# A change to a kernel

A Trainium2 kernel in raw Bass. Each change is traced through the code before it is run; then its result is given, and at the end why.

## The inputs

From the reference program:

~~~python
kernel_name = 'mk_adj_resnorm_d2_adj_r2_4db42d'
_drawn_inputs = setup_inputs
def setup_inputs(seed: int=0):
    np.random.seed(seed)
    _w = jnp.asarray
    def _rec_inputs():
        import jax
        import jax.numpy as jnp
        _gk = jax.random.key(seed)
        x = -0.0002928 + 1 * jax.random.normal(jax.random.fold_in(_gk, 1), (4096, 256), jnp.float32)
        _w = (1.0 + jnp.arange(4096, dtype=jnp.float32)) ** (-0.5)
        _w = _w / _w.mean()
        _pij = jnp.clip(0.00195312 * _w[:, None] * _w[None, :], 0.0, 1.0)
        _a = jax.random.uniform(jax.random.fold_in(_gk, 2), (4096, 4096)) < _pij
        adj = _a.astype(jnp.int32)
        return (x, adj)
    x, adj = _rec_inputs()
    def _L0_gnn_setup():
        import jax, jax.numpy as jnp
        import numpy as np
        EPS = 1e-08
        key = jax.random.key(seed)
        k1, k2, k3 = jax.random.split(key, 3)
        N, IN_DIM, OUT_DIM = (4096, 256, 256)
        h = jax.random.normal(k1, (N, IN_DIM), dtype=jnp.float32)
        adj = jax.random.randint(k2, (N, N), 0, 2, dtype=jnp.int32)
        W = jax.random.normal(k3, (OUT_DIM, IN_DIM), dtype=jnp.float32) * (1.0 / np.sqrt(IN_DIM))
        return {'h': h, 'adj': adj, 'W': W}
    _L0_gnn_all = _L0_gnn_setup()
    _L0_gnn_in = {k: v for k, v in _L0_gnn_all.items() if k in ('W',)}
    del _L0_gnn_all
    def _L1_gnn_setup():
        import jax, jax.numpy as jnp
        import numpy as np
        N, D_IN, D_OUT = (4096, 256, 256)
        key = jax.random.key(seed)
        ks = jax.random.split(key, 8)
        scale_in = 1.0 / np.sqrt(D_IN)
        scale_cat = 1.0 / np.sqrt(2 * D_OUT)
        return {'x': jax.random.normal(ks[0], (N, D_IN), dtype=jnp.float32), 'adj': jax.random.randint(ks[1], (N, N), 0, 2, dtype=jnp.int32), 'W_self': jax.random.uniform(ks[2], (D_IN, D_OUT), jnp.float32, -scale_in, scale_in), 'b_self': jax.random.uniform(ks[3], (D_OUT,), jnp.float32, -scale_in, scale_in), 'W_nb': jax.random.uniform(ks[4], (D_IN, D_OUT), jnp.float32, -scale_in, scale_in), 'b_nb': jax.random.uniform(ks[5], (D_OUT,), jnp.float32, -scale_in, scale_in), 'W_comb': jax.random.uniform(ks[6], (2 * D_OUT, D_OUT), jnp.float32, -scale_cat, scale_cat), 'b_comb': jax.random.uniform(ks[7], (D_OUT,), jnp.float32, -scale_cat, scale_cat)}
    _L1_gnn_all = _L1_gnn_setup()
    _L1_gnn_in = {k: v for k, v in _L1_gnn_all.items() if k in ('W_self', 'b_self', 'W_nb', 'b_nb', 'W_comb', 'b_comb')}
    del _L1_gnn_all
    return {'x': x, 'adj': adj, 'L0_gnn_W': _L0_gnn_in['W'], 'L1_gnn_W_self': _L1_gnn_in['W_self'], 'L1_gnn_b_self': _L1_gnn_in['b_self'], 'L1_gnn_W_nb': _L1_gnn_in['W_nb'], 'L1_gnn_b_nb': _L1_gnn_in['b_nb'], 'L1_gnn_W_comb': _L1_gnn_in['W_comb'], 'L1_gnn_b_comb': _L1_gnn_in['b_comb']}
def setup_inputs(seed=0):
    import zlib
    import numpy as np
    out = dict(_drawn_inputs(seed))
    spreads = {}
    factors = {'L1_gnn_b_self': 6.225, 'L1_gnn_b_nb': 5.271, 'L1_gnn_b_comb': 3.169}
    for name, (base, spread) in spreads.items():
        noise = np.random.default_rng([zlib.crc32(name.encode()), seed]).standard_normal(out[name].shape)
        drawn = base * np.exp(spread * noise) if base else spread * noise
        out[name] = jnp.asarray(drawn.astype(out[name].dtype))
    for name, factor in factors.items():
        out[name] = (out[name] * factor).astype(out[name].dtype)
    return out
~~~

## The kernel

This version passes the check below. Parts that the changes do not touch are left out, as marked.

~~~python
from contextlib import ExitStack
import concourse.bass as bass
from concourse import mybir
F32, F16, F8, I32, U8 = (mybir.dt.float32, mybir.dt.float16, mybir.dt.float8e4, mybir.dt.int32,
                          mybir.dt.uint8)
ALU = mybir.AluOpType
ACT = mybir.ActivationFunctionType
AX = mybir.AxisListType
P = 128
N, D = 4096, 256
KD = D // P
NB = N // P
GB = 4
G = NB // GB
GW = GB * P
# ... lines 16 to 22 left out
AUG = D + 2
# ... lines 24 to 27 left out
FEAT_RANGE = 16384.0
NORM_SCALE = 2048.0
# ... lines 30 to 35 stand in the diff
        engine.wait_ge(semaphore, value)
def wait_apart(engine, semaphore, value, passed):
    wait(engine, semaphore, value)
# ... lines 39 to 43 left out
class Steps:
    def __init__(self, engine, semaphore, base):
        self.engine, self.semaphore, self.base, self.count = engine, semaphore, base, 0
    def step(self, instruction):
        instruction.then_inc(self.semaphore, 1)
        self.count += 1
        return self.base + self.count
    def join(self, value):
# ... lines 52 to 57 stand in the diff
    xT_v = xT.rearrange("(k p) i -> p k i", p=P)
    x_v = x.rearrange("(g q p) d -> g p q d", q=GB, p=P)
    out_v = out.rearrange("(b p) d -> b p d", p=P)
    adjT_v = adjT.rearrange("(c s p) i -> c p s i", s=GB, p=P)
    adj_diag_v = bass.AP(adjT.tensor, 0, [[N + 1, P], [P * (N + 1), NB]])
    ctx = ExitStack()
    with ctx:
        def sb(name, shape, dt):
            return ctx.enter_context(nc.sbuf_tensor(name, shape, dt))
        def sem(name):
            return ctx.enter_context(nc.semaphore(name))
        big = sb("big", [P, G, GB * (AUG + D) // 2], F32)
        big16 = big[:, :, :].bitcast(F16)
        def wh_of(g):
            return partial_of(g)[:, :, 0:D]
# ... lines 73 to 82 left out
        unitT_hi = sb("unitT_hi", [P, KD, N], F16)
        unitT_lo = sb("unitT_lo", [P, KD, N], F16)
        feat = sb("feat", [P, G, GB * (AUG + D)], F16)
        def feat_hi_of(g):
# ... lines 87 to 98 stand in the diff
        prob_lo = sb("prob_lo", [P, GB, GW], F16)
        adj_sb = sb("adj_sb", [P, 4, 2 * GW], I32)
        mask = sb("mask", [P, 4, 2 * GW], F8)
        mgroup = sb("mgroup", [P, 2, NB * GW], F8)
        setup_w = mgroup[:, 0, :].bitcast(F32)
        w_selfT_sb = setup_w[:, 0:KD * D].rearrange("p (k n) -> p k n", k=KD)
        w_nbT_sb = setup_w[:, KD * D:2 * KD * D].rearrange("p (k n) -> p k n", k=KD)
        w_comb_sb = setup_w[:, 2 * KD * D:4 * KD * D].rearrange("p (k n) -> p k n", k=2 * KD)
        early_x1T = mgroup[:, 1, :].bitcast(F16).rearrange("p (g h k i) -> p g h k i", g=EARLY, h=2, k=KD)
# ... lines 108 to 111 left out
        bias_col = sb("bias_col", [P, 2 * KD], F32)
        agg_rows = sb("agg_rows", [P, 2 * D], F32)
        bias_wide = agg_rows[:, :].rearrange("p (k m) -> p k m", k=2 * KD)
        bias_comb = sb("bias_comb", [1, D], F32)
        bias_bc = sb("bias_bc", [P, D], F32)
        ident = sb("ident", [P, P], F32)
        ident16 = sb("ident16", [P, P], F16)
        ones = sb("ones", [P, P], F32)
# ... lines 120 to 122 left out
        mixw = rows
# ... lines 124 to 132 left out
        norm = sb("norm", [P, NB], F32)
        norm_row = sb("norm_row", [NB, P], F32)
        adj_diag = sb("adj_diag", [P, NB], I32)
# ... lines 136 to 144 left out
        extremes = sb("extremes", [P, 2], F32)
        scale_row = sb("scale_row", [1, 4], F32)
        scales = sb("scales", [P, 2], F32)
# ... lines 148 to 154 left out
        deg = sb("deg", [P, GB], F32)
        rdeg = sb("rdeg", [P, GB], F32)
# ... lines 157 to 164 stand in the diff
            return ps[:, 2 + u, 0:width]
        def attn_ps(q, width):
            return ps[:, 4 + q, 0:width]
        def z_ps(slot, half):
            return ps[:, 2 * (1 - slot) + half, :]
        def own_ps(b):
            return ps[:, b % 2, 0:D]
        def agg_ps(q, width):
            return ps[:, 4 + q, 0:width]
# ... lines 174 to 181 left out
        setup_loaded = sem("setup_loaded")
        diag_loaded = sem("diag_loaded")
# ... lines 184 to 188 left out
        wh_copied = sem("wh_copied")
        pool_step = sem("pool_step")
        norm_ready = sem("norm_ready")
# ... lines 192 to 204 stand in the diff
        mix_extremes_ready = sem("mix_extremes_ready")
        mix_extremes_stored = sem("mix_extremes_stored")
        mix_extremes_loaded = sem("mix_extremes_loaded")
        mixw_ready = sem("mixw_ready")
        scale_row_ready = sem("scale_row_ready")
        scales_done = sem("scales_done")
        scales_ready = sem("scales_ready")
# ... lines 212 to 247 left out
        dve_step = sem("dve_step")
# ... lines 249 to 257 left out
        def _(sync):
            def load_xT(g):
                sync.dma_start(xT_sb[:, g % 4], xT_v[:, :, g * GW:(g + 1) * GW]).then_inc(xT_loaded[g % 4], 16)
# ... lines 261 to 265 left out
            def load_direct(a, b, m, slot):
                sync.dma_start(adj_sb[:, slot, :].rearrange("p (s i) -> p s i", s=2),
                               adjT_v[b, :, 2 * m:2 * m + 2, a * GW:(a + 1) * GW]).then_inc(adj_loaded[slot], 16)
            def load_turned(a, b, h, slot):
                sync.dma_start(adj_sb[:, slot, :].rearrange("p (s i) -> p s i", s=GB),
                               adjT_v[a, :, :, bass.ds(b * GW + h * HW, HW)]).then_inc(adj_loaded[slot], 16)
            def load_unit(a, b, m, slot):
                if m % 2 == 0:
                    load_direct(a, b, m // 2, slot)
                else:
                    load_turned(a, b, m // 2, slot)
            def store_direct(a, b, m, slot):
                sync.dma_start(mask_spill[a, :, bass.ds(b * GB + 2 * m, 2), :],
                               mask[:, slot, :].bitcast(U8).rearrange("p (s i) -> p s i", s=2)).then_inc(mask_stored[slot], 16)
# ... lines 280 to 300 stand in the diff
            def load_norms(a):
                sync.dma_start(norm_bc[:, a % 2, :], norm_row_dram[a * GB:(a + 1) * GB, :].rearrange("b p -> (b p)").partition_broadcast(P)).then_inc(norm_bc_loaded, 16)
            load_norms(0)
            def diagonal(a):
                t0, _, u0 = tiles_before(a)
                for m in range(2):
                    slot = (u0 + m) % 4
# ... lines 308 to 312 left out
            def pair(a, b, last):
                t0, u0 = tiles_before(a)[0] + GB, tiles_before(a)[2] + 2
                for m in range(4):
                    slot = (u0 + m) % 4
                    wait_apart(sync, prob_ready, (b - a - 1) * STEP_TILES + (t0 + 2 * m + 2), sync_passed)
                    if not last:
                        load_unit(a, b + 1, m, slot)
                    elif m < 2:
                        load_direct(a + 1, a + 1, m, slot)
                    elif a + 2 < G:
                        load_unit(a + 1, a + 2, m - 2, slot)
                    wait_apart(sync, mask_ready, (b - a - 1) * 4 + (u0 + m + 1), sync_passed)
                    if m % 2 == 0:
                        store_direct(a, b, m // 2, slot)
                    else:
                        store_turned(a, b, m // 2, slot)
            def load_mgroup(ig, slot):
                sync.dma_start(mgroup[:, slot, :].bitcast(U8), mask_spill[ig].rearrange("p b i -> p (b i)")).then_inc(mgroup_loaded[slot], 16)
            def store_x1(a):
                sync.wait_ge(x1_ready, (a + 1) * GB)
                wait(sync, x1h_stored, 16 * 2 * a)
# ... lines 334 to 343 left out
            for a in range(G):
                if a + 1 < G:
# ... lines 346 to 353 stand in the diff
                if a == G - 1:
                    sync.wait_ge(score_done, G * NB)
                    for g in range(EARLY, G - 2):
                        load_x1T(g)
                wait(sync, summed_ready, a * GB)
# ... lines 359 to 371 left out
            for i in range(4):
                sync.wait_ge(mask_stored[i], 16 * (G * NB // 2 // 4))
# ... lines 374 to 388 left out
        def _(pool):
# ... lines 390 to 401 left out
            def norms(g):
# ... lines 403 to 408 left out
                pool.tensor_tensor(norm[:, cols], nsq[:, cols], rnorm[:, cols], ALU.mult).then_inc(pool_step, 1)
                pool.wait_ge(pool_step, g * 3 + 3)
                pool.tensor_tensor(unit_mul[:, cols], rnorm[:, cols], unit_scale[:, :], ALU.mult).then_inc(norm_ready, 1)
# ... lines 412 to 426 left out
        def _(act):
            def squares(g):
                act.wait_ge(wh_copied, g + 1)
                wait(act, nsq_ready, g)
                for b in range(GB):
# ... lines 432 to 445 stand in the diff
            squares(1)
            unit_heads(0)
            def setup_out(n, to, bank, width):
                act.wait_ge(setup_done, n + 1)
                act.wait_ge(nsq_ready, G)
                act.activation(to, ps[:, bank, 0:width], ACT.Copy).then_inc(setup_copied, 1)
            for g in range(1, G):
# ... lines 453 to 463 stand in the diff
                with act.If(eps_matters == 1):
                    wait_apart(act, score_damped, f + 1, act_passed)
                wait_apart(act, score_done, t + 1, act_passed)
                wait(act, prob_ready, t - since + 1)
                act.activation(expo[:, r, first:], score_ps(r)[:, first:], ACT.Exp,
                               scale=1.0 / (UNIT_SCALE * UNIT_SCALE)).then_inc(exp_ready, 1)
            def heads(t, s):
                act.wait_ge(prob_ready, t + 1)
                wait(act, attn_done, t - GB + 1)
                act.activation(prob_hi[:, s, :], prob[:, s, :], ACT.Copy, scale=PROB_SCALE).then_inc(prob_hi_ready, 1)
            def unit_mask(u_slot, s, stored):
                wait_apart(act, mask_stored[u_slot], stored, act_passed)
                act.activation(mask[:, u_slot, :], prob[:, s:s + 2, :].rearrange("p r i -> p (r i)"), ACT.Sign,
                               saturate=False).then_inc(mask_ready, 1)
# ... lines 478 to 488 stand in the diff
                        unit_mask(u % 4, j - 1, 16 * (u // 4))
            def pair(a, b):
                t0, f0, u0 = (first + more for first, more in zip(tiles_before(a), (GB, GB, 2)))
                n = b - a - 1
                tile = lambda j: n * STEP_TILES + (t0 + j)
                act.wait_ge(mirror_done, (a + 1) * (GB - 1))
                exponentials(tile(0), n * GB + f0, 0, GB)
                exponentials(tile(1), n * GB + (f0 + 1), 1, GB)
                for j in range(STEP_TILES):
                    if j == 2:
                        exponentials(tile(4), n * GB + (f0 + 2), 2, GB + 2)
                    heads(tile(j), j % GB)
                    if j == 3:
                        exponentials(tile(5), n * GB + (f0 + 3), 3, GB + 2)
                    if j % 2:
                        m = j // 2
                        unit_mask((u0 + m) % 4, (j - 1) % GB, n * 16 + 16 * ((u0 + m) // 4))
# ... lines 506 to 517 left out
            def value_heads(g):
                for u in range(2):
                    act.wait_ge(z_done, 2 * g + u + 1)
                    act.activation(z_hi_of(g)[:, 2 * u:2 * u + 2, 0:D], z_ps(g % 2, u).rearrange("p (b d) -> p b d", b=2),
                                   ACT.Copy, scale=VALUE_SCALE).then_inc(z_hi_ready, 1)
            def x1_head(a, q):
                act.wait_ge(rows_ready, a * GB + q + 1)
                act.activation(x1_hi_of(a)[:, q, :], x1_of(a)[:, q, :], ACT.Copy, scale=NORM_SCALE).then_inc(x1_hi_ready, 1)
# ... lines 526 to 539 left out
        def _(dve):
            def widen_biases():
                dve.wait_ge(setup_loaded, 16 * 6)
                dve.wait_ge(ones_ready, 2)
                for k in range(2 * KD):
                    ins = dve.tensor_scalar(bias_wide[:, k, :], ones[:, :], bias_col[:, k:k + 1], None, ALU.mult)
                ins.then_inc(bias_wide_ready, 1)
            def copy_wh(g):
                dve.wait_ge(wh_done, g + 1)
                dve.tensor_copy(wh_of(g), ps[:, 2 * (g % 2):2 * (g % 2) + 2, :].rearrange("p a (b d) -> p (a b) d", d=D)).then_inc(wh_copied, 1)
            def unit_tails(g):
# ... lines 551 to 590 stand in the diff
                dve.wait_ge(feat_hi_step, g + 1)
# ... lines 592 to 598 stand in the diff
                chain.join(chain.step(dve.tensor_scalar(diag_b[:, :], nsq[:, :], COS_EPS, None, ALU.add)))
                chain.join(chain.step(dve.reciprocal(diag_w[:, :], diag_b[:, :])))
                dve.tensor_tensor(diag_a[:, :], nsq[:, :], diag_w[:, :], ALU.mult).then_inc(diag_arg_ready, 1)
                dve.wait_ge(diag_loaded, 16)
                chain.join(chain.step(dve.tensor_scalar(diag_b[:, :], adj_diag[:, :], 0.0, -PROB_SCALE, ALU.is_gt, ALU.mult)))
                dve.wait_ge(diag_exp_ready, 1)
                chain.join(chain.step(dve.scalar_tensor_tensor(out=diag_w[:, :], in0=diag_b[:, :], scalar=PROB_SCALE,
                                                               in1=diag_e[:, :], op0=ALU.add, op1=ALU.mult)))
# ... lines 607 to 609 left out
            def weight_extreme(e, op):
                dve.wait_ge(setup_copied, 2)
                dve.tensor_reduce(mix_extremes[:, e:e + 1], mixw[:, :, :].rearrange("p k n -> p (k n)"), AX.X, op).then_inc(mix_extremes_ready, 1)
# ... lines 613 to 622 left out
            def split_weights(part):
                ks = slice(part * KD, (part + 1) * KD)
                chain.join(chain.step(dve.tensor_scalar(mixw_hi[:, ks, :], mixw[:, ks, :], mix_scales[:, 0:1], None, ALU.mult)))
                dve.scalar_tensor_tensor(out=mixw_lo[:, ks, :], in0=mixw[:, ks, :], scalar=mix_scales[:, 0:1],
                                         in1=mixw_hi[:, ks, :], op0=ALU.mult, op1=ALU.subtract).then_inc(mixw_ready, 1)
# ... lines 628 to 649 left out
            def mask_diagonal(a, t, f, j, u, u_slot, loaded):
                adj = adj_sb[:, u_slot, (j % 2) * GW:(j % 2 + 1) * GW]
                first = j * P
# ... lines 653 to 656 left out
                ins = dve.scalar_tensor_tensor(out=prob[:, j, first:], in0=adj[:, first:], scalar=0.0,
                                               in1=expo[:, j, first:], op0=ALU.is_gt, op1=ALU.mult)
                if j:
                    dve.wait_ge(mirror_done, a * (GB - 1) + j)
                    ins = dve.scalar_tensor_tensor(out=prob[:, j, 0:first], in0=adj[:, 0:first], scalar=0.0,
# ... lines 662 to 675 left out
            def turned_out(a, b, h, t):
                wait_apart(dve, attn_done, t + 1, dve_passed)
                for u in range(2):
                    to = partial_of(b)[:, 2 * h + u, :]
                    if a == 0:
                        ins = dve.scalar_tensor_tensor(out=to, in0=to, scalar=own_w[:, bass.ds(b * GB + 2 * h + u, 1)],
                                                       in1=turned_ps(u, D + 1), op0=ALU.mult, op1=ALU.add)
                    else:
                        ins = dve.tensor_tensor(to, to, turned_ps(u, D + 1), ALU.add)
                    ins.then_inc(turned_copied, 1)
            def attention_out(a, t):
                dve.wait_ge(attn_done, t + 1)
                for q in range(GB):
                    if a == 0:
                        ins = dve.scalar_tensor_tensor(out=summed[:, q, 0:D + 1], in0=partial_of(0)[:, q, :], scalar=own_w[:, q:q + 1],
                                                       in1=attn_ps(q, D + 1), op0=ALU.mult, op1=ALU.add)
                    else:
                        ins = dve.tensor_tensor(summed[:, q, 0:D + 1], partial_of(a)[:, q, :], attn_ps(q, D + 1), ALU.add)
# ... lines 694 to 707 left out
            def normalised(a, q):
# ... lines 709 to 712 left out
                dve.tensor_scalar(x1_of(a)[:, q, :], summed[:, q, 0:D], meanvar[:, q, 0:1],
                                  rstd[:, q:q + 1], ALU.subtract, ALU.mult).then_inc(rows_ready, 1)
            def split_x1(a, q):
# ... lines 716 to 720 left out
                dve.scalar_tensor_tensor(out=x1_lo_of(a)[:, q, :], in0=x1_of(a)[:, q, :], scalar=NORM_SCALE,
                                         in1=x1_hi_of(a)[:, q, :], op0=ALU.mult, op1=ALU.subtract).then_inc(x1_ready, 1)
# ... lines 723 to 734 left out
            def diagonal(a, between):
                t0, f0, u0 = tiles_before(a)
                for j in range(GB):
                    u = u0 + j // 2
                    if j == GB - 1 and a:
# ... lines 740 to 753 stand in the diff
                if a == 0:
                    split_features(b)
                for j in range(STEP_TILES):
                    u = u0 + j // 2
                    loaded = n * 16 + 16 * (u // 4 + 1)
                    if j == 3 and not first:
                        turned_out(a, b - 1, 1, tile(-1))
                    if j == 7:
                        turned_out(a, b, 0, tile(3))
                    if j in DIRECT:
                        r = DIRECT[j]
                        if j != 4:
                            damping(a, b * GB + r, tile(j), n * GB + (f0 + r), r)
                        mask_direct(tile(j), n * GB + (f0 + r), r, j % GB, n * 4 + u, u % 4, loaded)
                    else:
                        mask_turned(tile(j), j % GB, n * 4 + u, u % 4, loaded)
                    if j:
# ... lines 771 to 776 stand in the diff
                            between.pop(0)()
                tails(tile(STEP_TILES - 1), GB - 1)
            def value_tails(g):
                for u in range(2):
                    dve.wait_ge(z_hi_ready, 2 * g + u + 1)
                    dve.scalar_tensor_tensor(out=z_lo_of(g)[:, 2 * u:2 * u + 2, :], in0=z_ps(g % 2, u).rearrange("p (b d) -> p b d", b=2),
                                             scalar=VALUE_SCALE, in1=z_hi_of(g)[:, 2 * u:2 * u + 2, 0:D],
                                             op0=ALU.mult, op1=ALU.subtract).then_inc(z_ready, 1)
            between = []
            for a in range(G):
                diagonal(a, between)
# ... lines 788 to 798 stand in the diff
                if a < G - 1:
                    pair(a, G - 1, a == G - 2, between)
                for n, piece in enumerate(between):
# ... lines 802 to 806 left out
                between = norm_work(a)
# ... lines 808 to 814 left out
            def own_out(b):
                dve.wait_ge(own_done, b + 1)
                if b < GB:
                    dve.wait_ge(rows_ready, NB)
                else:
                    dve.wait_ge(y_ready, b - GB + 1)
                dve.scalar_tensor_tensor(out=summed[:, b % GB, 0:D], in0=own_ps(b), scalar=mix_scales[:, 2:3],
                                         in1=bias_bc[:, :], op0=ALU.mult, op1=ALU.add).then_inc(own_ready, 1)
            def block_out(b):
# ... lines 824 to 826 left out
                dve.tensor_scalar(deg[:, q:q + 1], agg_ps(q, D + 1)[:, D:D + 1], ones[:, 0:1], mix_scales[:, 3:4],
                                  ALU.max, ALU.mult).then_inc(deg_step, 1)
# ... lines 829 to 839 left out
            def finish(b):
                q = b % GB
                dve.wait_ge(rstd_ready, NB + b + 1)
                wait(dve, y_stored[q], b // GB * 16)
                dve.tensor_scalar(rows[:, q, :], summed[:, q, 0:D], meanvar[:, q, 0:1], rstd[:, q:q + 1],
                                  ALU.subtract, ALU.mult).then_inc(y_ready, 1)
            dve.wait_ge(setup_copied, 3)
# ... lines 847 to 855 left out
        def _(pe):
            def project(g):
                if g:
                    pe.wait_ge(xT_loaded[g % 4], 16 * (g // 4 + (1 if g % 4 else 0)))
                wait(pe, wh_copied, g - 1)
                for b in range(GB):
                    if g == 0:
                        pe.wait_ge(x0_loaded[b], 16)
                    for k in range(KD):
# ... lines 865 to 888 stand in the diff
                tgt = slice(a * GW + first, (a + 1) * GW)
                to = score_ps(j)[:, first:]
                for k in range(KD):
                    pe.matmul(to, unitT_hi[:, k, src], unitT_lo[:, k, tgt], start=(k == 0), stop=False)
                    pe.matmul(to, unitT_hi[:, k, src], unitT_hi[:, k, tgt], start=False, stop=False)
                    ins = pe.matmul(to, unitT_lo[:, k, src], unitT_hi[:, k, tgt], start=False, stop=(k == KD - 1))
                ins.then_inc(score_done, 1)
            def mirror(a, j):
                if j:
                    pe.wait_ge(exp_ready, tiles_before(a)[1] + j + 1)
# ... lines 899 to 936 stand in the diff
                wait(pe, prob_ready, t - 1)
                for s in range(2):
                    for u in range(2):
                        ins = pe.transpose(score_ps(j)[:, (2 * s + u) * P:(2 * s + u + 1) * P],
                                           expo[:, 2 * h + u, (2 * qp + s) * P:(2 * qp + s + 1) * P], ident[:, :])
                ins.then_inc(score_done, 1)
            def add_up(acc, s, cols, g, r, start, stop):
                pe.matmul(acc(D + 1), prob_hi[:, s, cols], feat_hi_of(g)[:, r, 0:D + 1], start=start, stop=False)
                pe.matmul(acc(D), prob_hi[:, s, cols], feat_lo_of(g)[:, r, :], start=False, stop=False)
                return pe.matmul(acc(D + 1), prob_lo[:, s, cols], feat_hi_of(g)[:, r, 0:D + 1], start=False, stop=stop)
            def attend_direct(a, g, r, t, s, start, stop):
                pe.wait_ge(prob_lo_ready, t + 1)
                for q in range(GB):
                    if start:
                        wait(pe, attn_copied, (a - 1) * GB + q + 1)
                    ins = add_up(lambda w: attn_ps(q, w), s, slice(q * P, (q + 1) * P), g, r, start, stop)
                ins.then_inc(attn_done, 1)
            def attend_turned(a, t, s, qp, copied):
                pe.wait_ge(prob_lo_ready, t + 1)
                if qp == 0:
                    wait(pe, turned_copied, copied)
                for r in range(2):
                    for u in range(2):
                        ins = add_up(lambda w: turned_ps(u, w), s, slice((2 * r + u) * P, (2 * r + u + 1) * P),
                                     a, 2 * qp + r, qp == 0 and r == 0, qp == 1 and r == 1)
                ins.then_inc(attn_done, 1)
            def front(a, b, j):
# ... lines 964 to 971 left out
                if j in DIRECT:
                    direct_scores(a, b * GB + DIRECT[j], t, j)
# ... lines 974 to 976 left out
            def ahead(a, b, j, last):
                size = GB if b is None else STEP_TILES
                if j + AHEAD < size:
                    front(a, b, j + AHEAD)
# ... lines 981 to 986 stand in the diff
                    front(a, b + 1, j + AHEAD - size)
                else:
                    front(a + 1, None, j + AHEAD - size)
            def diagonal(a):
# ... lines 991 to 996 left out
            def pair(a, b, last):
                t0 = tiles_before(a)[0] + GB
                halves = 2 * sum(G - 1 - k for k in range(a))
                n = b - a - 1
                if a == 0:
# ... lines 1002 to 1007 stand in the diff
                    if j in DIRECT:
                        attend_direct(a, b, DIRECT[j], t, j % GB, False, last and j == 5)
                    else:
                        h, qp = TURNED[j]
                        attend_turned(a, t, j % GB, qp, n * 4 + 2 * (halves + h))
            front(0, None, 2)
# ... lines 1014 to 1022 stand in the diff
            pe.wait_ge(prob_ready, G * NB)
            pe.wait_ge(turned_copied, G * (G - 1) * 2)
            pe.wait_ge(mixw_ready, 2)
            def combined(to, hi, lo, part, done):
                for k in range(KD):
                    pe.matmul(to, hi[:, k], mixw_hi[:, part * KD + k, :], start=(k == 0), stop=False)
                    pe.matmul(to, hi[:, k], mixw_lo[:, part * KD + k, :], start=False, stop=False)
                    ins = pe.matmul(to, lo[:, k], mixw_hi[:, part * KD + k, :], start=False, stop=(k == KD - 1))
                if done is not None:
                    ins.then_inc(done, 1)
            def values(g):
# ... lines 1034 to 1039 left out
                wait(pe, z_ready, 2 * (g - 1))
# ... lines 1041 to 1044 left out
            def own(b):
                g, cols = b // GB, slice(b % GB * P, (b % GB + 1) * P)
                pe.wait_ge(x1T_loaded[g], 16 * 2)
                wait(pe, own_ready, b - 1)
                combined(own_ps(b), x1T_of(g, 0)[:, :, cols], x1T_of(g, 1)[:, :, cols], 0, own_done)
            def add_neighbours(b, sources):
                q, slot = b % GB, b // GB % 2
                for g in sources:
                    for r in range(GB):
# ... lines 1054 to 1056 left out
                        ins = pe.matmul(agg_ps(q, D), lhsT, z_lo_of(g)[:, r, :], start=False, stop=(jb == NB - 1))
# ... lines 1058 to 1118 left out
~~~

## The check

Each version is built for the chip and then run in the instruction-level simulator with its race detector on. The run must end, and the outputs must be finite and agree with the reference within bounds. A version can fail by a data race, a semaphore race, a deadlock, NaN or inf, wrong values, a read of memory that it has not written, or a refusal by the build. The simulator fills memory that was never written with NaN and refuses most reads of bytes that still belong to an earlier tile.

## Change 1, to the kernel above

~~~diff
--- before.py
+++ after.py
@@ -30,6 +30,8 @@
 VALUE_RANGE = 128.0
 VALUE_SCALE = 1.0 / (VALUE_RANGE * NORM_SCALE)
 EARLY = 4
+UNIT_SLOTS = 4
+PROMPT = 6
 EPS_MATTERS_BELOW = 0.5
 def wait(engine, semaphore, value):
     if not (isinstance(value, int) and value <= 0):
@@ -52,6 +54,7 @@
         self.engine.wait_ge(self.semaphore, value)
 def gnn_program(nc, xT, x, adjT, w0T, w_selfT, b_self, w_nbT, b_nb, w_comb, b_comb, out):
     mask_spill = nc.dram_tensor("mask_spill", [G, P, NB, GW], U8, kind="Internal").ap()
+    unit_dram = nc.dram_tensor("unit_dram", [G, 2, GW, D], F16, kind="Internal").ap()
     x1h_dram = nc.dram_tensor("x1h_dram", [2, G, GW, D], F16, kind="Internal").ap()
     mix_extremes_dram = nc.dram_tensor("mix_extremes_dram", [P, 2], F32, kind="Internal").ap()
     norm_row_dram = nc.dram_tensor("norm_row_dram", [NB, P], F32, kind="Internal").ap()
@@ -87,12 +90,13 @@
             return feat[:, g, 0:GB * AUG].rearrange("p (b d) -> p b d", d=AUG)
         def feat_lo_of(g):
             return feat[:, g, GB * AUG:GB * (AUG + D)].rearrange("p (b d) -> p b d", d=D)
+        def unit_of(g):
+            return feat[:, G // 2 + g % UNIT_SLOTS, 0:2 * GB * D].rearrange("p (h b d) -> p h b d", h=2, b=GB)
         def x1_of(g):
             return feat[:, g, 0:2 * GB * D].bitcast(F32).rearrange("p (b d) -> p b d", d=D)
         work = sb("work", [P, 8 * GW], F32)
         xT_sb = feat[:, :, :].bitcast(F32).rearrange("p g d -> p (g d)")[:, 0:4 * KD * GW].rearrange(
             "p (r k i) -> p r k i", r=4, k=KD)
-        unit = work[:, 4 * GW:8 * GW].bitcast(F16).rearrange("p (r h b d) -> p r h b d", r=2, h=2, b=GB)
         expo = work[:, 0:4 * GW].rearrange("p (r i) -> p r i", r=GB)
         prob = work[:, 4 * GW:8 * GW].rearrange("p (r i) -> p r i", r=GB)
         prob_hi = sb("prob_hi", [P, GB, GW], F16)
@@ -157,8 +161,8 @@
         ps = ctx.enter_context(nc.psum_tensor("ps", [P, 8, GW], F32))
         def wh_ps(slot, b):
             return ps[:, 2 * slot + b // 2, (b % 2) * D:(b % 2 + 1) * D]
-        def unitT_ps(slot, half):
-            return ps[:, 4 + 2 * half + slot, :].bitcast(F16).rearrange("p (k i) -> p k i", k=KD)
+        def unitT_ps(half):
+            return ps[:, 4 + 2 * half, :].bitcast(F16).rearrange("p (k i) -> p k i", k=KD)
         def score_ps(tile):
             return ps[:, tile % 2, :]
         def turned_ps(u, width):
@@ -192,13 +196,15 @@
         unit_hi_ready = sem("unit_hi_ready")
         unit_ready = sem("unit_ready")
         unitT_done = sem("unitT_done")
-        unitT_hi_ready = sem("unitT_hi_ready")
-        unitT_lo_ready = sem("unitT_lo_ready")
+        unitT_ready = sem("unitT_ready")
+        unit_stored = [sem(f"unit_stored{g}") for g in range(G)]
+        unitT_loaded = [sem(f"unitT_loaded{g}") for g in range(G)]
         bias_wide_ready = sem("bias_wide_ready")
         setup_done = sem("setup_done")
         setup_copied = sem("setup_copied")
         extremes_ready = sem("extremes_ready")
         extremes_turned = sem("extremes_turned")
+        norms_turned = sem("norms_turned")
         norms_copied = sem("norms_copied")
         norm_row_stored = sem("norm_row_stored")
         norm_bc_loaded = sem("norm_bc_loaded")
@@ -280,21 +286,37 @@
             def store_turned(a, b, h, slot):
                 sync.dma_start(mask_spill[b, :, a * GB:(a + 1) * GB, h * HW:(h + 1) * HW],
                                mask[:, slot, :].bitcast(U8).rearrange("p (s i) -> p s i", s=GB)).then_inc(mask_stored[slot], 16)
-            load_direct(0, 0, 0, 0)
-            load_direct(0, 0, 1, 1)
-            sync.dma_start(w_selfT_sb, w_selfT.rearrange("(k p) n -> p k n", p=P)).then_inc(setup_loaded, 16)
-            sync.dma_start(w_nbT_sb, w_nbT.rearrange("(k p) n -> p k n", p=P)).then_inc(setup_loaded, 16)
-            sync.dma_start(w_comb_sb, w_comb.rearrange("(k p) n -> p k n", p=P)).then_inc(setup_loaded, 16)
-            with nc.allow_non_contiguous_dma(reason="biases as columns, the diagonal: single elements"):
-                sync.dma_start(bias_col[:, 0:KD], b_self.rearrange("(k p) -> p k", p=P)).then_inc(setup_loaded, 16)
-                sync.dma_start(bias_col[:, KD:2 * KD], b_nb.rearrange("(k p) -> p k", p=P)).then_inc(setup_loaded, 16)
-                sync.dma_start(bias_comb[:, :], b_comb.rearrange("(a n) -> a n", a=1)).then_inc(setup_loaded, 16)
-                sync.dma_start(adj_diag[:, :], adj_diag_v).then_inc(diag_loaded, 16)
+            def load_setup():
+                sync.dma_start(w_selfT_sb, w_selfT.rearrange("(k p) n -> p k n", p=P)).then_inc(setup_loaded, 16)
+                sync.dma_start(w_nbT_sb, w_nbT.rearrange("(k p) n -> p k n", p=P)).then_inc(setup_loaded, 16)
+                sync.dma_start(w_comb_sb, w_comb.rearrange("(k p) n -> p k n", p=P)).then_inc(setup_loaded, 16)
+                with nc.allow_non_contiguous_dma(reason="biases as columns, the diagonal: single elements"):
+                    sync.dma_start(bias_col[:, 0:KD], b_self.rearrange("(k p) -> p k", p=P)).then_inc(setup_loaded, 16)
+                    sync.dma_start(bias_col[:, KD:2 * KD], b_nb.rearrange("(k p) -> p k", p=P)).then_inc(setup_loaded, 16)
+                    sync.dma_start(bias_comb[:, :], b_comb.rearrange("(a n) -> a n", a=1)).then_inc(setup_loaded, 16)
+                    sync.dma_start(adj_diag[:, :], adj_diag_v).then_inc(diag_loaded, 16)
+            def store_units(g):
+                sync.wait_ge(unit_ready, g + 1)
+                sync.dma_start(unit_dram[g].rearrange("h (b p) d -> p h b d", p=P), unit_of(g)).then_inc(unit_stored[g], 16)
+            def load_unitT(g):
+                sync.wait_ge(unit_stored[g], 16)
+                for half, to in enumerate((unitT_hi, unitT_lo)):
+                    sync.dma_start_transpose(to[:, :, g * GW:(g + 1) * GW], unit_dram[g, half]).then_inc(unitT_loaded[g], 16)
             for g in range(4, G):
                 sync.wait_ge(wh_done, g - 3)
                 load_xT(g)
+                if g == 4:
+                    load_setup()
+                if g == 5:
+                    load_direct(0, 0, 0, 0)
+                    load_direct(0, 0, 1, 1)
+            for g in range(1, PROMPT):
+                store_units(g)
+                if g > 1:
+                    load_unitT(g - 1)
             load_unit(0, 1, 0, 2)
             load_unit(0, 1, 1, 3)
+            load_unitT(PROMPT - 1)
             sync.wait_ge(norms_copied, 1)
             sync.dma_start(norm_row_dram[:, :], norm_row[:, :]).then_inc(norm_row_stored, 16)
             sync.wait_ge(norm_row_stored, 16)
@@ -346,8 +368,16 @@
                     wait(sync, prob_ready, tiles_before(a)[0])
                     load_norms(a + 1)
                 diagonal(a)
+                if a == 0:
+                    pair(0, 1, False)
+                    store_units(PROMPT)
+                    pair(0, 2, False)
+                    store_units(PROMPT + 1)
+                    load_unitT(PROMPT)
+                    pair(0, 3, False)
+                    load_unitT(PROMPT + 1)
                 if a < G - 2:
-                    with sync.Fori(a + 1, G - 1) as b:
+                    with sync.Fori(a + 1 if a else 4, G - 1) as b:
                         pair(a, b, False)
                 if a < G - 1:
                     pair(a, G - 1, True)
@@ -432,14 +462,14 @@
                     ins = act.activation(rows[:, b, :], wh_of(g)[:, b, :], ACT.Square,
                                          accum_out=nsq[:, g * GB + b:g * GB + b + 1])
                 ins.then_inc(nsq_ready, 1)
-            def unitT_out(g):
-                act.wait_ge(unitT_done, g + 1)
-                act.activation(unitT_hi[:, :, g * GW:(g + 1) * GW], unitT_ps(g % 2, 0), ACT.Copy).then_inc(unitT_hi_ready, 1)
             def unit_heads(g):
                 act.wait_ge(norm_ready, g + 1)
-                wait(act, unitT_done, g - 1)
+                if g == UNIT_SLOTS:
+                    act.wait_ge(unitT_done, 1)
+                if g > UNIT_SLOTS:
+                    act.wait_ge(unit_stored[g - UNIT_SLOTS], 16)
                 for b in range(GB):
-                    ins = act.activation(unit[:, g % 2, 0, b, :], wh_of(g)[:, b, :], ACT.Copy,
+                    ins = act.activation(unit_of(g)[:, 0, b, :], wh_of(g)[:, b, :], ACT.Copy,
                                          scale=unit_mul[:, g * GB + b:g * GB + b + 1])
                 ins.then_inc(unit_hi_ready, 1)
             squares(0)
@@ -453,11 +483,6 @@
                 if g + 1 < G:
                     squares(g + 1)
                 unit_heads(g)
-                if g == G - 2:
-                    setup_out(0, mixw[:, 0:KD, :].rearrange("p k n -> p (k n)"), 3, KD * D)
-                if g == G - 1:
-                    setup_out(1, mixw[:, KD:2 * KD, :].rearrange("p k n -> p (k n)"), 1, KD * D)
-                unitT_out(g - 1)
             act.wait_ge(flag_ready, 1)
             eps_matters = act.value_load(eps_flag[0:1, 0:1], min_val=0, max_val=1)
             def exponentials(t, f, r, since, first=0):
@@ -478,11 +503,12 @@
             def diagonal(a):
                 t0, f0, u0 = tiles_before(a)
                 exponentials(t0, f0, 0, STEP_TILES)
-                if a == 0:
-                    unitT_out(G - 1)
                 for j in range(GB):
                     if j + 1 < GB:
                         exponentials(t0 + j + 1, f0 + j + 1, j + 1, STEP_TILES if j == 0 else STEP_TILES - 2, (j + 1) * P)
+                    if a == 0 and j == 0:
+                        setup_out(0, mixw[:, 0:KD, :].rearrange("p k n -> p (k n)"), 5, KD * D)
+                        setup_out(1, mixw[:, KD:2 * KD, :].rearrange("p k n -> p (k n)"), 7, KD * D)
                     heads(t0 + j, j)
                     if j % 2:
                         u = u0 + j // 2
@@ -551,40 +577,39 @@
                 dve.wait_ge(unit_hi_ready, g + 1)
                 dve.wait_ge(wh_copied, g + 1)
                 for b in range(GB):
-                    ins = dve.scalar_tensor_tensor(out=unit[:, g % 2, 1, b, :], in0=wh_of(g)[:, b, :],
+                    ins = dve.scalar_tensor_tensor(out=unit_of(g)[:, 1, b, :], in0=wh_of(g)[:, b, :],
                                                    scalar=unit_mul[:, g * GB + b:g * GB + b + 1],
-                                                   in1=unit[:, g % 2, 0, b, :], op0=ALU.mult, op1=ALU.subtract)
+                                                   in1=unit_of(g)[:, 0, b, :], op0=ALU.mult, op1=ALU.subtract)
                 ins.then_inc(unit_ready, 1)
-            def unitT_out(g):
-                dve.wait_ge(unitT_done, g + 1)
-                dve.tensor_copy(unitT_lo[:, :, g * GW:(g + 1) * GW], unitT_ps(g % 2, 1)).then_inc(unitT_lo_ready, 1)
+            def unitT_out():
+                dve.wait_ge(unitT_done, 1)
+                dve.tensor_copy(unitT_hi[:, :, 0:GW], unitT_ps(0)).then_inc(unitT_ready, 1)
+                dve.tensor_copy(unitT_lo[:, :, 0:GW], unitT_ps(1)).then_inc(unitT_ready, 1)
             chain = Steps(dve, dve_step, 0)
             copy_wh(0)
             copy_wh(1)
             for g in range(G):
                 if g + 2 < G:
                     copy_wh(g + 2)
-                if g < G - 1:
+                if g < PROMPT:
                     unit_tails(g)
+                if g == 1:
+                    unitT_out()
                 if g == 2:
                     widen_biases()
-                if 0 < g < G - 1:
-                    unitT_out(g - 1)
             dve.wait_ge(norm_ready, G)
             dve.reduce_max(extremes[:, 0:1], norm[:, :], AX.X)
             dve.tensor_reduce(extremes[:, 1:2], norm[:, :], AX.X, ALU.min).then_inc(extremes_ready, 1)
-            for g in range(G):
+            for g in range(G // 2):
                 dve.memset(feat_hi_of(g)[:, :, D:D + 1], 1.0)
             dve.wait_ge(extremes_turned, 1)
-            chain.join(chain.step(dve.reduce_max(scale_row[0:1, 2:3], ps[0:1, 2, 0:P], AX.X)))
+            chain.join(chain.step(dve.reduce_max(scale_row[0:1, 2:3], ps[0:1, 4, 0:P], AX.X)))
             chain.join(chain.step(dve.tensor_scalar(scale_row[0:1, 1:2], scale_row[0:1, 2:3], 1e-30, 1.0 / FEAT_RANGE, ALU.max, ALU.mult)))
             dve.reciprocal(scale_row[0:1, 0:1], scale_row[0:1, 1:2]).then_inc(scale_row_ready, 1)
-            chain.join(chain.step(dve.tensor_reduce(scale_row[0:1, 3:4], ps[0:1, 2, P:2 * P], AX.X, ALU.min)))
+            chain.join(chain.step(dve.tensor_reduce(scale_row[0:1, 3:4], ps[0:1, 4, P:2 * P], AX.X, ALU.min)))
             dve.tensor_scalar(eps_flag[0:1, :], scale_row[0:1, 3:4], EPS_MATTERS_BELOW, None, ALU.is_lt).then_inc(flag_ready, 1)
-            dve.tensor_copy(norm_row[:, :], ps[0:NB, 2, 2 * P:3 * P]).then_inc(norms_copied, 1)
             dve.wait_ge(scales_done, 1)
-            dve.tensor_copy(scales[:, :], ps[:, 2, 3 * P:3 * P + 2]).then_inc(scales_ready, 1)
-            unit_tails(G - 1)
+            dve.tensor_copy(scales[:, :], ps[:, 4, 3 * P:3 * P + 2]).then_inc(scales_ready, 1)
             dve.wait_ge(scales_ready, 1)
             def split_features(g):
                 dve.tensor_scalar(feat_hi_of(g)[:, :, 0:D], wh_of(g), scales[:, 0:1], None, ALU.mult).then_inc(feat_hi_step, 1)
@@ -592,7 +617,6 @@
                 dve.scalar_tensor_tensor(out=feat_lo_of(g), in0=wh_of(g), scalar=scales[:, 0:1],
                                          in1=feat_hi_of(g)[:, :, 0:D], op0=ALU.mult, op1=ALU.subtract).then_inc(feat_ready, 1)
             split_features(0)
-            unitT_out(G - 2)
             dve.wait_ge(flag_ready, 1)
             eps_matters = dve.value_load(eps_flag[0:1, 0:1], min_val=0, max_val=1)
             def diagonal_weights():
@@ -740,14 +764,15 @@
                         turned_out(a - 1, G - 1, 1, t0 - 1)
                     damping(a, a * GB + j, t0 + j, f0 + j, j, j * P)
                     mask_diagonal(a, t0 + j, f0 + j, j, u, u % 4, 16 * (u // 4 + 1))
-                    if a == 0 and j == 0:
-                        unitT_out(G - 1)
                     if j:
                         tails(t0 + j - 1, j - 1)
+                    if a == 0 and j == 1:
+                        dve.wait_ge(norms_turned, 1)
+                        dve.tensor_copy(norm_row[:, :], ps[0:NB, 2, 0:P]).then_inc(norms_copied, 1)
                     if between and 0 < a < G - 1 and j < GB - 1:
                         between.pop(0)()
                 tails(t0 + GB - 1, GB - 1)
-            def pair(a, b, first, between):
+            def pair(a, b, first, between, late=None):
                 t0, f0, u0 = (before + more for before, more in zip(tiles_before(a), (GB, GB, 2)))
                 n = b - a - 1
                 tile = lambda j: n * STEP_TILES + (t0 + j)
@@ -771,6 +796,8 @@
                         tails(tile(j - 1), (j - 1) % GB)
                     if j == 2:
                         damping(a, b * GB + 2, tile(4), n * GB + (f0 + 2), 2)
+                    if late is not None and j == 5:
+                        unit_tails(late)
                     if between and j != 3:
                         between.pop(0)()
                         if a == G - 2:
@@ -788,11 +815,15 @@
                 if a == 0:
                     diagonal_weights()
                     between = [lambda: weight_extreme(0, ALU.max), lambda: weight_extreme(1, ALU.min)]
-                unrolled = list(range(a + 1, G - 1))[:2 if a else 1]
+                unrolled = list(range(a + 1, G - 1))[:2]
                 for b in unrolled:
-                    pair(a, b, b == a + 1, between)
+                    pair(a, b, b == a + 1, between, PROMPT + b - 1 if a == 0 else None)
                 if a == 0:
                     between = [weight_scales, lambda: split_weights(0), lambda: split_weights(1)]
+                    for g in range(1, G):
+                        dve.wait_ge(unit_stored[g], 16)
+                    for g in range(G // 2, G):
+                        dve.memset(feat_hi_of(g)[:, :, D:D + 1], 1.0)
                 if a + 1 + len(unrolled) < G - 1:
                     with dve.Fori(a + 1 + len(unrolled), G - 1) as b:
                         pair(a, b, False, None)
@@ -865,24 +896,20 @@
                         ins = pe.matmul(wh_ps(g % 2, b), xT_sb[:, g % 4, k, b * P:(b + 1) * P], w0T_sb[:, k, :],
                                         start=(k == 0), stop=(k == KD - 1))
                 ins.then_inc(wh_done, 1)
-            def turn_units(g):
-                pe.wait_ge(unit_ready, g + 1)
-                wait(pe, unitT_hi_ready, g - 1)
-                wait(pe, unitT_lo_ready, g - 1)
+            def turn_units():
+                pe.wait_ge(unit_ready, 1)
                 for half in range(2):
                     for b in range(GB):
                         for k in range(KD):
-                            ins = pe.transpose(unitT_ps(g % 2, half)[:, k, b * P:(b + 1) * P],
-                                               unit[:, g % 2, half, b, k * P:(k + 1) * P], ident16[:, :])
+                            ins = pe.transpose(unitT_ps(half)[:, k, b * P:(b + 1) * P],
+                                               unit_of(0)[:, half, b, k * P:(k + 1) * P], ident16[:, :])
                 ins.then_inc(unitT_done, 1)
             pe.wait_ge(w0_loaded, 16)
             pe.wait_ge(consts_ready, 2)
-            for g in range(4):
+            for g in range(G):
                 project(g)
-            for g in range(G - 4):
-                turn_units(g)
-                project(g + 4)
-            turn_units(G - 4)
+                if g == 3:
+                    turn_units()
             def direct_scores(a, jb, t, j, first=0):
                 wait(pe, prob_ready, t - 1)
                 src = bass.ds(jb * P, P)
@@ -899,38 +926,31 @@
                     for r in range(j):
                         ins = pe.transpose(score_ps(j)[:, r * P:(r + 1) * P], expo[:, r, j * P:(j + 1) * P], ident[:, :])
                     ins.then_inc(mirror_done, 1)
-            pe.wait_ge(wh_copied, G)
-            pe.wait_ge(unitT_hi_ready, 1)
-            pe.wait_ge(unitT_lo_ready, 1)
-            direct_scores(0, 0, 0, 0)
             def combine(part, w, bank):
                 for h in range(KD):
                     for k in range(KD):
                         ins = pe.matmul(ps[:, bank, h * D:(h + 1) * D], w[:, k, h * P:(h + 1) * P],
                                         w_comb_sb[:, part * KD + k, :], start=(k == 0), stop=(k == KD - 1))
                 ins.then_inc(setup_done, 1)
+            pe.wait_ge(unitT_ready, 2)
+            pe.wait_ge(wh_copied, G - 1)
+            direct_scores(0, 0, 0, 0)
             pe.wait_ge(setup_loaded, 16 * 6)
-            combine(0, w_selfT_sb, 3)
-            turn_units(G - 3)
-            combine(1, w_nbT_sb, 1)
-            turn_units(G - 2)
+            combine(0, w_selfT_sb, 5)
+            combine(1, w_nbT_sb, 7)
             pe.wait_ge(extremes_ready, 1)
-            pe.transpose(ps[0:1, 2, 0:P], extremes[:, 0:1], ident[:, :])
-            pe.transpose(ps[0:1, 2, P:2 * P], extremes[:, 1:2], ident[:, :])
-            pe.transpose(ps[0:NB, 2, 2 * P:3 * P], norm[:, :], ident[:, :]).then_inc(extremes_turned, 1)
+            pe.transpose(ps[0:1, 4, 0:P], extremes[:, 0:1], ident[:, :])
+            pe.transpose(ps[0:1, 4, P:2 * P], extremes[:, 1:2], ident[:, :]).then_inc(extremes_turned, 1)
+            direct_scores(0, 1, 1, 1, P)
+            pe.wait_ge(wh_copied, G)
+            pe.transpose(ps[0:NB, 2, 0:P], norm[:, :], ident[:, :]).then_inc(norms_turned, 1)
             pe.wait_ge(scale_row_ready, 1)
-            pe.wait_ge(norms_copied, 1)
-            pe.matmul(ps[:, 2, 3 * P:3 * P + 2], ones[0:1, :], scale_row[0:1, 0:2], start=True, stop=True).then_inc(scales_done, 1)
-            pe.wait_ge(setup_copied, 2)
-            direct_scores(0, 1, 1, 1, P)
-            turn_units(G - 1)
+            pe.matmul(ps[:, 4, 3 * P:3 * P + 2], ones[0:1, :], scale_row[0:1, 0:2], start=True, stop=True).then_inc(scales_done, 1)
             pe.wait_ge(bias_wide_ready, 1)
-            pe.wait_ge(setup_copied, 1)
             for k in range(2 * KD):
                 pe.matmul(ps[:, 3, 0:D], bias_wide[:, k, :], w_comb_sb[:, k, :], start=(k == 0), stop=False)
             pe.matmul(ps[:, 3, 0:D], ones[0:1, :], bias_comb[0:1, :], start=False, stop=True).then_inc(setup_done, 1)
-            pe.wait_ge(unitT_hi_ready, G)
-            pe.wait_ge(unitT_lo_ready, G)
+            pe.wait_ge(setup_copied, 2)
             pe.wait_ge(scales_ready, 1)
             def turned_scores(t, j, h, qp, f):
                 pe.wait_ge(exp_ready, f + 1)
@@ -981,6 +1001,8 @@
                 elif b is None:
                     if j + AHEAD == size:
                         mirror(a, GB - 1)
+                        if a == 0:
+                            pe.wait_ge(unitT_loaded[1], 32)
                     if a + 1 < G:
                         front(a, a + 1, j + AHEAD - size)
                 elif not last:
@@ -1002,6 +1024,7 @@
                     pe.wait_ge(feat_ready, b + 1)
                     if isinstance(b, int) and b == 1:
                         pe.wait_ge(setup_copied, 3)
+                        pe.wait_ge(norms_copied, 1)
                 for j in range(STEP_TILES):
                     ahead(a, b, j, last)
                     t = n * STEP_TILES + (t0 + j)
@@ -1014,9 +1037,17 @@
             for a in range(G):
                 diagonal(a)
                 if a == 0:
-                    pair(0, 1, False)
-                if a < G - 2:
-                    with pe.Fori(max(a + 1, 2), G - 1) as b:
+                    for b, needed in ((1, (2,)), (2, (3, 4, 5)), (5, (6, 7))):
+                        for g in needed:
+                            pe.wait_ge(unitT_loaded[g], 32)
+                        if b == 2:
+                            with pe.Fori(2, 5) as b:
+                                pair(0, b, False)
+                        else:
+                            pair(0, b, False)
+                    pair(0, 6, False)
+                elif a < G - 2:
+                    with pe.Fori(a + 1, G - 1) as b:
                         pair(a, b, False)
                 if a < G - 1:
                     pair(a, G - 1, True)
~~~

### Trace

1. Hunks in order.
- Constants `UNIT_SLOTS = 4` and `PROMPT = 6`; new DRAM `unit_dram`.
- `unit` moves from `work` to `feat[:, 4 + g % 4]`.
- `unitT_ps` becomes one bank per half, 4 and 6.
- Semaphores: `unitT_ready`, `unit_stored[g]`, `unitT_loaded[g]` and `norms_turned` are added; `unitT_hi_ready` and `unitT_lo_ready` go.
- Sync: setup loads move into the xT loop; unit stores and DMA transposes are added; pairs (0,1) to (0,3) are unrolled.
- ACT: `unit_heads` gets new waits; `setup_out` 0 and 1 move into `diagonal(0)`, banks 5 and 7.
- DVE: one `unitT_out`; tails 6 and 7 are late; extremes and scales move to bank 4; the `norm_row` copy moves into `diagonal(0)` at j == 1; memsets of groups 4 to 7 are delayed.
- PE: all projections come first, one `turn_units`, the setup section is reordered, and waits on `unitT_loaded` are added.

2. Does `unit_of` overlap `xT_sb`? A feat group is 4*(258+256) = 2056 F16, or 4112 bytes. `xT_sb` takes 4*2*512 F32 = 16384 bytes, below 4*4112 = 16448. Units begin at group 4 and use 2048 of its 2056 elements. They are disjoint.

3. Reuse of unit slots. g = 4 takes the slot of g = 0 after `act.wait_ge(unitT_done, 1)`, and the PE transposes came after `unit_ready` 1, hence after the tails' reads. g = 5, 6, 7 wait for `unit_stored[1]`, `[2]`, `[3]` at 16. DVE's low half follows `unit_hi_ready`, so it inherits that order. Each store has its own semaphore, and the full 16 means the data has landed. This closes.

4. Prologue progress. PE runs project(0..3), then `pe.wait_ge(unit_ready, 1)`. DVE at g = 0 needs `copy_wh(2)` (wh_done 3) and unit_heads(0), which follows squares(1). None of these needs `turn_units`. DVE at g = 1 does `copy_wh(3)`, tails(1), then waits `unitT_done` 1. PE's project(4) needs `wh_copied` 3, already given. Sync stores units 1 to 5, which need tails up to 5, and those need unit_stored[1] only. No cycle appears.

5. Late units. `unrolled` for a = 0 is [1, 2], so `late` is 6 and then 7. Sync runs pair(0,1), store 6, pair(0,2), store 7, transpose 6, pair(0,3), transpose 7. PE waits for group 2 before pair 1, groups 3, 4, 5 before pairs 2 to 4, and groups 6, 7 before pair 5. Pairs 1 to 6 front their own tiles and those of b + 1 only, and pair 7 its own and the next diagonal's, so every read follows its load. Transposes 6 and 7 need pairs 2 and 3 at most, so PE's wait before pair 5 can be met.

6. Does `split_features` overwrite a waiting unit? Pairs 1 and 2 write feat[1] and feat[2]. Before the Fori from 3, DVE waits `unit_stored[1..7]`, then memsets column D of groups 4 to 7. Feat[4] is written only at b = 4. Late tails read `wh_of(6)` and `wh_of(7)` before `turned_out(0, 6, ...)` and `turned_out(0, 7, ...)` change those partials. This closes.

7. The DMA transpose: F16, SBUF destination, source rows 512 and columns 256, issued from SP. The Trainium skill's DMA page asks for a 2-byte dtype, an SBUF destination and HWDGE; all hold. All the printed ones sit on one queue, so the two-stream corruption warning is not met by them.

8. Banks 0 to 3. `pe.wait_ge(wh_copied, G - 1)` frees banks 0 and 1 (group 6) for `direct_scores`. Bank 2 takes the norm transpose only after `wh_copied` G. The next printed writer of bank 2, `turned_ps(0)` in pair 1, follows `pe.wait_ge(norms_copied, 1)`. Bank 3's bias matmuls follow the same `wh_copied` wait. Closed.

9. Banks 5, 6, 7. `unitT_ready` 2 covers DVE's reads of 4 and 6 before anything else. `combine` fills 5 and 7; ACT copies both, and PE waits `setup_copied` 2 before the attention tiles. ACT reaches these copies after exponentials 0 and 1, whose scores PE issued earlier. Closed.

10. Bank 4, DVE side, in order: `reduce_max(scale_row[0:1, 2:3], ps[0:1, 4, 0:P]...)`, the clamp, `dve.reciprocal(...).then_inc(scale_row_ready, 1)`, and only then `tensor_reduce(scale_row[0:1, 3:4], ps[0:1, 4, P:2 * P], AX.X, ALU.min)`. The minimum, which reads bank 4, partition 0, follows the incrementing instruction in queue order.

11. Bank 4, PE side: `pe.wait_ge(scale_row_ready, 1)` and at once `pe.matmul(ps[:, 4, 3 * P:3 * P + 2], ones[0:1, :], scale_row[0:1, 0:2], ...)`. It writes all 128 partitions of bank 4, quadrant 0 included. Is the minimum's read ordered before this write by another wait? Candidates on PE are `setup_loaded`, `extremes_ready`, `wh_copied` G and `scale_row_ready`. All are met without the minimum having run.

12. The previous arrangement had, between those two lines, `pe.wait_ge(norms_copied, 1)`. `norms_copied` was then posted by the copy behind the joined minimum on DVE, so it carried the missing order. The change moves that copy to `diagonal(0)` and deletes the wait at this point; the wait that returns in pair 1 is far too late. `flag_ready`, posted after the minimum, is not waited on by PE here.

13. Do disjoint columns save it? Columns are 128..255 against 384..385, so no bytes are shared. The Trainium skill's PSUM page says a TensorE write and a VectorE read in one bank and one 32-partition quadrant collide even at disjoint columns; the hardware neither stalls nor arbitrates, and a colliding reader mostly gets wrong data. Both engines are released by the completion of the same reciprocal, so the two accesses lie close together in time.

14. The `norm_row` delay: sync's `norms_copied` wait is now met only after DVE's `damping` for j = 0 and 1. If damping waits for the loaded norms outside its eps branch, that would hang. The body of `damping` is left out. ACT's matching wait sits under `act.If(eps_matters == 1)`, and norms of random 256-wide rows near 16 keep the flag at 0. No finding rests on this.

15. Weighing. The slot reuse, transposes and late units are all closed by waits. The one fault on printed lines is bank 4: DVE's minimum against PE's scales matmul, with nothing between them after the `norms_copied` wait left. It is unordered on every schedule and likely to overlap. The remaining doubt is whether the detector judges PSUM by bank or by bytes. The forecast is a PSUM bank conflict, a data race.

Verdict before the run: it fails with a data race (chance of passing: 27 in 100).

### Result

The version failed with a data race.

~~~text
PsumBankConflict: PSUM bank conflict (core 0): PE WRITE(ps) and the earlier DVE READ(ps) both use PSUM bank 4, partitions 0-31, and nothing orders them: the earlier instruction is DVE instruction #48 and engine PE is only synchronized with DVE instructions through #47.
Prior Instruction I-2998 : DVE TensorReduce out=[dt.float32@scale_row_set+3:[[4, 1], [1, 1]]] in=[dt.float32@ps_set+2176:[[4096, 1], [1, 128]]] op=AluOpType.min axis=AxisListType.X  update:S[dve_step]++1
Current Instruction I-8242 :  PE Matmult wait:S[scale_row_ready]>=1 out=[dt.float32@ps_set+2432:[[4096, 128], [1, 2]]] in=[dt.float32@scale_row_set:[[4, 1], [1, 2]], dt.float32@ones_set:[[128, 1], [1, 128]]] start_tensor_calc=True stop_tensor_calc=True tile_size=(32, 128) tile_position=(0, 0)  update:S[scales_done]++1
~~~

## Trying a fix

Steps 10 to 12 found this: DVE #48 is the minimum's read of bank 4, PE's write is the scales matmul, and `scale_row_ready` covers DVE only through #47, the reciprocal. The joined minimum has to precede that increment; swapping two lines supplies this without restoring the early `norms_copied`.

~~~diff
--- before.py
+++ after.py
@@ -606,6 +606,6 @@
             chain.join(chain.step(dve.reduce_max(scale_row[0:1, 2:3], ps[0:1, 4, 0:P], AX.X)))
             chain.join(chain.step(dve.tensor_scalar(scale_row[0:1, 1:2], scale_row[0:1, 2:3], 1e-30, 1.0 / FEAT_RANGE, ALU.max, ALU.mult)))
+            chain.join(chain.step(dve.tensor_reduce(scale_row[0:1, 3:4], ps[0:1, 4, P:2 * P], AX.X, ALU.min)))
             dve.reciprocal(scale_row[0:1, 0:1], scale_row[0:1, 1:2]).then_inc(scale_row_ready, 1)
-            chain.join(chain.step(dve.tensor_reduce(scale_row[0:1, 3:4], ps[0:1, 4, P:2 * P], AX.X, ALU.min)))
             dve.tensor_scalar(eps_flag[0:1, :], scale_row[0:1, 3:4], EPS_MATTERS_BELOW, None, ALU.is_lt).then_inc(flag_ready, 1)
             dve.wait_ge(scales_done, 1)
~~~

The join completes the minimum before the reciprocal starts, so PE's wait on `scale_row_ready` now covers both reads of bank 4. The clamp is still joined ahead of the reciprocal, the step counts stay the same, and the minimum needs only `extremes_turned`, so no cycle arises. The remaining risk is a fault the first one hid: the left-out `damping` waiting for norms outside its branch, or the transposes. Passing is likely. Chance of passing: 85 in 100.

The patched version passed the check.

The pass confirms the order at bank 4 and on the drawn inputs no second fault; the patched version was not run on a chip. The swap cures the fault; the reciprocal now also follows the minimum, whose value it does not use. "has to precede that increment" is too strong: a PE wait on `flag_ready` before the matmul would also supply the order.

## Why change 1 failed

The deciding rule, from the Trainium skill's PSUM page and applied by the checker, is per bank and 32-partition quadrant, whatever the columns. Before the change both accesses lay in bank 2, and `pe.wait_ge(norms_copied, 1)` protected them. On a chip, by that page, an overlap raises `PSUM_COLLISION` and can corrupt the read, here the minimum behind `eps_flag`; this was not run.

The trace in hindsight. The trace's forecast of failure was right. Steps 10 to 12 decided it, naming the exact pair and the lost `norms_copied` wait; step 13 supplied the bank rule.

Three details are wrong. Step 1 says "all projections come first" on PE: `turn_units()` stands between `project(3)` and `project(4)`, as step 4 has it. Step 13 says that both engines are "released by the completion of the same reciprocal": that holds for PE only, since no wait stands between the reciprocal and DVE's minimum, which follows it in queue order; the missing order does not depend on this. Step 4 says tails up to 5 "need unit_stored[1] only": `unit_heads(4)` also waits `unitT_done` at 1. That is posted before PE's project(4), so the no-cycle finding stands.

Step 15's doubt, bank or bytes, is settled by the message: the checker judges bank and partitions. Step 14 rests on the left-out body of `damping`; the patched version keeps the same late `norms_copied` order and passes, so the drawn inputs do not hang there. The branch for `eps_matters == 1` stays unsettled.

To carry over. When a change removes or delays a wait, check which other accesses it ordered: a PSUM access by PE, ACT or DVE must be ordered against every access to the same bank and 32-partition quadrant by another of these engines, even at other columns, and an increment posted before the last access of one engine does not order that access before the other engine's.
